# A change to a kernel

A Trainium2 kernel in raw Bass. Each change is traced through the code before it is run; then its result is given, and at the end why.

## The inputs

From the reference program:

~~~python
kernel_name = 'mk_adaln_ffn_d1_seqx_r4_78fc6b'
~~~

The reference program's inputs, by name, type and shape:

~~~text
x: float32 [32, 256, 256]
cond_512: float32 [32, 128]
L0_cond_k_aff_w: float32 [256, 128]
L0_cond_k_aff_b: float32 [256]
L0_cond_k_w: float32 [256, 256]
L0_cond_k_b: float32 [256]
L0_cond_o_aff_w: float32 [256, 128]
L0_cond_o_aff_b: float32 [256]
L0_cond_o_w: float32 [256, 256]
L0_cond_o_b: float32 [256]
L0_ffn_router_w: float32 [16, 256]
L0_ffn_gate_up_proj: float32 [16, 256, 512]
L0_ffn_down_proj: float32 [16, 256, 256]
L0_ffn_shared_gate_w: float32 [1024, 256]
L0_ffn_shared_up_w: float32 [1024, 256]
L0_ffn_shared_down_w: float32 [256, 1024]
~~~

## The kernel

This version passes the check below. Parts that the changes do not touch are left out, as marked.

~~~python
from contextlib import ExitStack
import concourse.bass as bass
from concourse import mybir
F32 = mybir.dt.float32
F32R = mybir.dt.float32r
BF16 = mybir.dt.bfloat16
I32 = mybir.dt.int32
ALU = mybir.AluOpType
ACT = mybir.ActivationFunctionType
AX = mybir.AxisListType
P = 128
BATCH, SEQ, F = 32, 256, 256
HEADS, D = 16, 16
EXPERTS, EF = 16, 256
SF = 1024
TOKENS = BATCH * SEQ
KT = F // P
CHUNK = 512
TILES = CHUNK // P
CB = CHUNK // SEQ
NCHUNK = TOKENS // CHUNK
Q = 4
PAIRS = 16
JT = SF // P
NMOD = 6
ROUTED = TOKENS // P + EXPERTS
LEAD = 7
SPLITS = 4
UNROLL = 10
TABLE = EXPERTS * TOKENS + ROUTED * P
EMPTY = TOKENS
UP_FIRST = 3
LATE_GU = 2
LATE_DOWN = 5
EXPERTS_IN = 16 * (2 * EXPERTS + 1)
EPS = 1e-8
SCALE = 1.0 / D ** 0.5
C_ID = 0
C_TRI = C_ID + P
C_PAR = C_TRI + P
C_REV = C_PAR + 2
C_BASE = C_REV + EXPERTS
C_STEP = C_BASE + EXPERTS
C_TILE = C_STEP + TOKENS // P
C_TOK = C_TILE + ROUTED
C_END = C_TOK + TILES
ARENA = UNROLL * 2 * F + 6 * F + UNROLL * F
def build_program(nc, xT, x, condT, k_affT, k_wT, k_b, o_affT, o_wT, bias_cols, routerT,
                  gate_up, down, sh_gateT, sh_upT, sh_downT, consts, out):
    demod_rows = nc.dram_tensor("demod_rows", [BATCH, F], F32).ap()
    slot_table = nc.dram_tensor("slot_table", [TABLE, 1], I32).ap()
    y_rows = nc.dram_tensor("y_rows", [TOKENS + 1, F], F32).ap()
    rows = nc.dram_tensor("routed_rows", [TOKENS + 1, 2 * F], F32).ap()
    ctx = ExitStack()
    with ctx:
        def sb(name, shape, dt=F32):
            return ctx.enter_context(nc.sbuf_tensor("sb_" + name, shape, dt))
        made = {}
        passed = {nc.sync: "loads_passed", nc.gpsimd: "indirect_passed"}
        def sem(name):
            if name not in made:
                made[name] = ctx.enter_context(nc.semaphore(name))
            return made[name]
        def wait(eng, name, n):
            if not isinstance(n, int) or n > 0:
                eng.wait_ge(sem(name), n)
            if not isinstance(n, int) and eng in passed:
                eng.sem_inc(sem(passed[eng]), 1)
        cst = sb("consts", [P, C_END])
        tri = sb("tri", [P, P], BF16)
# ... lines 71 to 110 left out
        keyT = part(32 * HEADS)
        val = part(2, PAIRS * 32)
        keysum = part(PAIRS * HEADS)
        sc = part(32, HEADS)
        probT = part(2, PAIRS * 32)
        ot = part(D, 32)
        att = part(HEADS * D)
# ... lines 118 to 176 left out
        before = part(ROUTED, EXPERTS)[0:1]
        weighed = part(ROUTED, EXPERTS)[0:1]
        bank = [ctx.enter_context(nc.psum_tensor(f"bank{i}", [P, 512], F32)) for i in range(8)]
        ps_gate, ps_up, ps_sh0, ps_sh1, ps_k, ps_s, ps_o, ps_t = bank
        row_banks = (ps_s, ps_o, ps_t, ps_sh1)
        HALF = P + EXPERTS
# ... lines 183 to 193 left out
        def gate_up_of(eng, i):
            at = eng.value_load(woff[0:1, bass.ds(i, 1)], min_val=0, max_val=(EXPERTS - 1) * KT * F)
            return gu_flat[:, bass.ds(at * 2, KT * 2 * EF)]
        @block.sync
        def _(sp):
# ... lines 199 to 229 left out
            def load_slots(g, u):
                at = sp.value_load(off[0:1, bass.ds(UNROLL * g + u, 1)], min_val=0, max_val=TABLE - P)
                wait(sp, f"res_out{u}", 16 * g)
                sp.dma_start(idx[:, u:u + 1], slot_table[bass.ds(at, P), :]).then_inc(sem(f"idx_in{u}"), 16)
            def load_slots_first():
                sp.wait_ge(sem("list_ready"), 2)
                sp.wait_ge(sem("slots_out"), 16 * TILES * NCHUNK)
                for u in range(LEAD):
                    load_slots(0, u)
            def load_wide(lo, k0=0, k1=KT):
                sp.dma_start(e_gu[:, bass.ds(lo, 1), k0:k1, :].rearrange("p e k f -> p (e k) f"),
                             gate_up[bass.ds(lo, 1), k0 * P:k1 * P, :].rearrange("e (k p) f -> p (e k) f", p=P))\
                    .then_inc(sem("expert_in"), 16)
            def load_deep(lo):
                sp.dma_start(e_down[:, bass.ds(lo, 1), :, :].rearrange("p e k f -> p (e k) f"),
                             down[bass.ds(lo, 1), :, :].rearrange("e (k p) f -> p (e k) f", p=P))\
                    .then_inc(sem("expert_in"), 16)
            def chunk(it, att_on, ffn_on, ahead, wide=False, deep=False):
                if ffn_on:
                    wait(sp, "base_out", 16 * (it - 1))
                    sp.dma_start(base[:, :, :], x[bass.ds((it - 1) * TILES, TILES), :, :].rearrange("t p f -> p t f"))\
                        .then_inc(sem("residual_in"), 16)
                if ahead:
                    wait(sp, "wkb_ready", it + 1)
                    sp.dma_start(demod_b[:, :, :],
                                 demod_rows[bass.ds((it + 1) * CB, CB), :].partition_broadcast(P))\
                        .then_inc(sem("demod_in"), 16)
                if ffn_on:
                    wait(sp, "ys_ready", TILES * it)
                    sp.dma_start(rows[bass.ds((it - 1) * CHUNK, CHUNK), 0:F].rearrange("(t p) f -> p t f", p=P),
                                 ys[:, :, :]).then_inc(sem("ys_out"), 16)
                    sp.dma_start(y_rows[bass.ds((it - 1) * CHUNK, CHUNK), :].rearrange("(t p) f -> p t f", p=P),
                                 ys[:, :, :]).then_inc(sem("ys_out"), 16)
                if ahead:
                    wait(sp, "proj_done", TILES * (it + 1))
                    sp.dma_start(xt[:, :, :], xT[bass.ds(it + 1, 1), :, :, :].rearrange("a p k t -> p (a k) t"))\
                        .then_inc(sem("xt_in"), 16)
                if wide:
                    load_wide(it)
                if deep:
                    load_deep(it)
                if not att_on:
                    sp.wait_ge(sem("y_done"), KT * NCHUNK)
                    load_deep(EXPERTS - LATE_DOWN)
                    sp.wait_ge(sem("up_done"), JT * (NCHUNK - 1) + 4)
                    load_wide(EXPERTS - 2)
                    load_deep(EXPERTS - 4)
                    load_deep(EXPERTS - 3)
                    load_slots_first()
                    sp.wait_ge(sem("up_done"), JT * (NCHUNK - 1) + 6)
                    load_wide(EXPERTS - 1, 0, 1)
                    load_deep(EXPERTS - 2)
                    sp.wait_ge(sem("up_done"), JT * NCHUNK)
                    load_wide(EXPERTS - 1, 1, 2)
                    load_deep(EXPERTS - 1)
                if ffn_on:
                    wait(sp, "base_ready", 2 * it)
                    sp.dma_start(rows[bass.ds((it - 1) * CHUNK, CHUNK), F:2 * F].rearrange("(t p) f -> p t f", p=P),
                                 base[:, :, :]).then_inc(sem("base_out"), 16)
# ... lines 289 to 304 left out
        def _(pool):
# ... lines 306 to 330 left out
            def gather(g, u):
                wait(pool, f"idx_in{u}", 16 * (g + 1))
                pool.indirect_dma_start(gat[:, u, :], None, rows[:, :],
                                        bass.IndirectOffsetOnAxis(idx[:, u:u + 1], 0), bounds_check=TOKENS, oob_is_err=False)\
                    .then_inc(sem(f"gat_in{u}"), 16)
            def gather_first(u):
                pool.indirect_dma_start(gat[:, u, 0:F], None, y_rows[:, :],
                                        bass.IndirectOffsetOnAxis(idx[:, u:u + 1], 0), bounds_check=TOKENS,
                                        oob_is_err=False).then_inc(sem(f"gat_in{u}"), 16)
            def gather_second(u):
                pool.indirect_dma_start(gat[:, u, F:2 * F], None, rows.rearrange("r (h f) -> (r h) f", h=2),
                                        bass.IndirectOffsetOnAxis(idx_half[:, u:u + 1], 0),
                                        bounds_check=2 * TOKENS + 1, oob_is_err=False)\
                    .then_inc(sem(f"late_in{u}"), 16)
# ... lines 345 to 350 left out
            def step(g, u, last_body):
                if not (last_body and u + LEAD >= UNROLL):
                    gather(g + (u + LEAD) // UNROLL, (u + LEAD) % UNROLL)
                scatter(g, u)
# ... lines 355 to 376 left out
        def _(pe):
            mm = nc.tensor.matmul
            cond = ot[:, :, :].rearrange("p d h -> p (d h)")[:, 0:BATCH]
            affo = sc[:, :, :].rearrange("p a b -> p (a b)")[:, 0:F]
            pe.wait_ge(sem("cond_in"), 48)
            for w in range(2 * KT):
                src = att[:, (w % KT) * P:(w % KT + 1) * P] if w < KT else affo[:, (w % KT) * P:(w % KT + 1) * P]
                last = mm(ps_k[:, w * BATCH:(w + 1) * BATCH], src, cond, start=True, stop=True)
            last.then_inc(sem("style_done"), 1)
            pe.wait_ge(sem("squares_ready"), 2)
            sq = kpad[:, :, :, :].rearrange("p h s d -> p (h s d)")
            w2 = val[:, :, :]
            for k in range(KT):
                last = mm(ps_s[0:BATCH, 0:F], sq[:, k * BATCH:(k + 1) * BATCH], w2[:, 0, k * F:(k + 1) * F],
                          start=(k == 0), stop=(k == KT - 1))
            last.then_inc(sem("sumsq_done"), 1)
            for o in range(KT):
                for k in range(KT):
                    last = mm(ps_o[:, o * BATCH:(o + 1) * BATCH], w2[:, 1, k * F + o * P:k * F + (o + 1) * P],
                              sq[:, (KT + k) * BATCH:(KT + k + 1) * BATCH], start=(k == 0), stop=(k == KT - 1))
            last.then_inc(sem("sumsq_done"), 1)
            pe.wait_ge(sem("demod_k"), 1)
            dk = sc[0:BATCH, :, :].rearrange("p a b -> p (a b)")
            for b in range(CB):
                last = mm(ps_t[:, b * F:(b + 1) * F], ident[0:BATCH, b:b + 1].to_broadcast([BATCH, P]),
                          dk[:, F:2 * F], start=(b == 0), stop=(b == CB - 1), skip_group_check=True)
            last.then_inc(sem("demod_spread"), 1)
            def project(it, t):
                if t == 0:
                    wait(pe, "wkb_ready", it + 1)
                    wait(pe, "xt_in", 16 * (it + 1))
                    wait(pe, "base_ready", 2 * (it - 1) - 1)
                for k in range(KT):
                    last = mm(ps_k[:, 0:F], xt[:, k, t * P:(t + 1) * P], wkb[:, t // (TILES // CB), k, :],
                              start=(k == 0), stop=(k == KT - 1))
                last.then_inc(sem("proj_done"), 1)
            def gram(it, t, ffn_on):
                wait(pe, "keysum_ready", TILES * it + t + 1)
                wait(pe, "s_taken", TILES * it + t)
                if t == 0 and ffn_on:
                    wait(pe, "ys_ready", TILES * it)
                pe.sem_inc(sem("products_passed"), 1)
                for pr in range(PAIRS):
                    for q in range(Q):
                        last = mm(ps_s[32 * q:32 * q + HEADS, 32 * pr:32 * pr + 32],
                                  keysum[32 * q:32 * q + 32, HEADS * pr:HEADS * (pr + 1)],
                                  keyT[32 * q:32 * q + 32, 32 * pr:32 * pr + 32],
                                  start=True, stop=True, tile_position=(32 * q, 32 * q), skip_group_check=True)
                last.then_inc(sem("gram_done"), 1)
            def attend(it, t):
                pe.wait_ge(sem("banks_set"), 2)
                wait(pe, "probT_ready", TILES * it + t + 1)
                wait(pe, "o_taken", TILES * it + t)
                for pr in range(PAIRS):
                    for q in range(Q):
                        last = mm(ps_o[32 * q:32 * q + HEADS, 32 * pr:32 * pr + 32],
                                  probT[32 * q:32 * q + 32, t % 2, 32 * pr:32 * pr + HEADS],
                                  val[32 * q:32 * q + 32, t % 2, 32 * pr:32 * pr + 32],
                                  start=True, stop=True, tile_position=(32 * q, 32 * q), skip_group_check=True)
                last.then_inc(sem("av_done"), 1)
            def turn(it, t):
                wait(pe, "att_ready", TILES * it + t + 1)
                if t == 0:
                    wait(pe, "ys_ready", TILES * it)
                    wait(pe, "rank_taken", it)
                wait(pe, "aT_lo_ready", TILES * it + t)
                for k in range(KT):
                    last = nc.tensor.transpose(ps_t[:, k * P:(k + 1) * P], att[:, k * P:(k + 1) * P], ident)
                last.then_inc(sem("turn_done"), 1)
            def out_linear(it):
                wait(pe, "aT_lo_ready", TILES * (it + 1))
                for o in range(KT):
                    bk = (ps_k, ps_t)[o]
                    cols = slice(o * P, (o + 1) * P)
                    for k in range(KT):
                        mm(bk[:, :], wo_hi[:, k, cols], aT_hi[:, k, :], start=(k == 0), stop=False)
                        mm(bk[:, :], wo_hi[:, k, cols], aT_lo[:, k, :], start=False, stop=False)
                        last = mm(bk[:, :], wo_lo[:, k, cols], aT_hi[:, k, :], start=False, stop=(k == KT - 1))
                    last.then_inc(sem("y_done"), 1)
            def product(bk, hi, lo, j, f):
                for k in range(KT):
                    if j == 0 and f is not None:
                        wait(pe, "y_lo_ready", KT * f + k + 1)
                    mm(bk[:, :], hi[:, j, k, :], y_hi[:, k, :], start=(k == 0), stop=False)
                    mm(bk[:, :], hi[:, j, k, :], y_lo[:, k, :], start=False, stop=False)
                    last = mm(bk[:, :], lo[:, j, k, :], y_hi[:, k, :], start=False, stop=(k == KT - 1))
                return last
            def shared_gate(f, j):
                if j == 0:
                    wait(pe, "y_hi_ready", KT * (f + 1))
                wait(pe, "silu_ready", JT * f + j)
                product(ps_gate, gate_hi, gate_lo, j, f).then_inc(sem("gate_done"), 1)
            def shared_up(f, j):
                wait(pe, "hid_ready", JT * f + j)
                product(ps_up, up_hi, up_lo, j, None).then_inc(sem("up_done"), 1)
            def shared_out(f, j):
                wait(pe, "hid_lo_ready", JT * f + j + 1)
                if j == 0:
                    wait(pe, "base_ready", 2 * f)
                    wait(pe, "ys_ready", TILES * (f + 1))
                for o, bk in ((1, ps_sh1), (0, ps_sh0)):
                    cols = slice(o * P, (o + 1) * P)
                    mm(bk[:, :], down_hi[:, j, cols], hid_hi[:, :], start=(j == 0), stop=False)
                    mm(bk[:, :], down_hi[:, j, cols], hid_lo[:, :], start=False, stop=False)
                    last = mm(bk[:, :], down_lo[:, j, cols], hid_hi[:, :], start=False, stop=(j == JT - 1))
                last.then_inc(sem("down_done"), 1)
            def turn_rows(f):
                wait(pe, "sharedT_ready", KT * (f + 1))
                for n, bk in summed:
                    for t in (2 * n, 2 * n + 1):
                        for o in range(KT):
                            last = nc.tensor.transpose(bk[:, (t % 2) * F + o * P:(t % 2) * F + (o + 1) * P],
                                                       sharedT[:, o, t * P:(t + 1) * P], ident)
                    last.then_inc(sem("rows_turned"), 1)
            def route_in(f):
                wait(pe, "yT_ready", KT * CB * (f + 1))
                wait(pe, "s_taken", TILES * (f + 1))
                wait(pe, "o_taken", TILES * (f + 1))
                for t in range(TILES):
                    if t == TILES - 1:
                        wait(pe, "sharedT_ready", KT * f - 1)
                    for k in range(KT):
                        last = mm(row_banks[t][:, k * P:(k + 1) * P + EXPERTS], yT[:, k, t * P:(t + 1) * P],
                                  turner[:, k * HALF:(k + 1) * HALF], start=(k == 0),
                                  stop=(k == KT - 1), skip_group_check=True)
                    last.then_inc(sem("yrow_done"), 1)
            def route_rank(f):
                wait(pe, "onehot_ready", f + 1)
                wait(pe, "ys_ready", TILES * f + 3)
                width = TILES * EXPERTS
                oh = onehot[:, :, :].rearrange("p t e -> p (t e)")
                at = 2 * HALF
                mm(ps_t[:, at:at + width], tri[:, :], oh, start=True, stop=False, skip_group_check=True)
                for t in range(TILES - 1):
                    lo = (t + 1) * EXPERTS
                    mm(ps_t[:, at + lo:at + width], ones[:, :], oh[:, 0:width - lo], start=False, stop=False,
                       skip_group_check=True)
                for t in range(TILES):
                    last = mm(ps_t[:, at + width:at + width + EXPERTS], ones[:, :], oh[:, t * EXPERTS:(t + 1) * EXPERTS],
                              start=False, stop=(t == TILES - 1), skip_group_check=True)
                last.then_inc(sem("rank_done"), 1)
            def narrow_products(it, j, ffn_on):
                if 1 <= j <= TILES:
                    gram(it, j - 1, ffn_on)
                if 1 <= j < TILES:
                    project(it, j)
            def chunk(it, att_on, ffn_on, first_ffn=False):
                f = it - 1
                for j in range(JT):
                    if ffn_on:
                        if j == 0:
                            route_in(f)
                            if not first_ffn:
                                turn_rows(f - 1)
                        shared_gate(f, j)
                    if att_on and j > UP_FIRST:
                        narrow_products(it, j, ffn_on)
                    if ffn_on:
                        shared_up(f, j)
                    if att_on and j <= UP_FIRST:
                        narrow_products(it, j, ffn_on)
                    if ffn_on:
                        if j == 1:
                            route_rank(f)
                        if j >= 1:
                            shared_out(f, j - 1)
                    if att_on:
                        if j == 0:
                            project(it, j)
                        if 2 <= j <= TILES + 1:
                            attend(it, j - 2)
                        if 3 <= j <= TILES + 2:
                            turn(it, j - 3)
                if att_on:
                    out_linear(it)
                if ffn_on:
                    shared_out(f, JT - 1)
            pe.wait_ge(sem("banks_set"), 2)
            pe.wait_ge(sem("wo_lo_ready"), 1)
            chunk(0, True, False)
            pe.wait_ge(sem("shared_in"), 96)
            pe.wait_ge(sem("weights_hi"), 3 * SPLITS)
            pe.wait_ge(sem("weights_lo"), 3 * SPLITS)
            chunk(1, True, True, True)
            with pe.Fori(2, NCHUNK) as it:
                chunk(it, True, True)
            chunk(NCHUNK, False, True)
            pe.wait_ge(sem("ys_ready"), TILES * NCHUNK)
            pe.wait_ge(sem("gat_in0"), 16)
            for k in range(KT):
                last = nc.tensor.transpose(bank[0][:, k * P:(k + 1) * P], gat[:, 0, k * P:(k + 1) * P], ident)
            last.then_inc(sem("rx_done"), 1)
            turn_rows(NCHUNK - 1)
            pe.wait_ge(sem("expert_in"), EXPERTS_IN)
            pe.wait_ge(sem("list_ready"), 2)
            dn_flat = e_down[:, :, :, :].rearrange("p e k f -> p (e k f)")
            def routed(g, u, first_body, last_body):
                i = UNROLL * g + u
                if not (last_body and u == UNROLL - 1):
                    n = u + 1
                    wait(pe, f"gat_in{n % UNROLL}", 16 * (g + 1 + n // UNROLL))
                    wait(pe, "rx_lo_ready", i)
                    for k in range(KT):
                        last = nc.tensor.transpose(bank[n % 2][:, k * P:(k + 1) * P],
                                                   gat[:, n % UNROLL, k * P:(k + 1) * P], ident)
                    last.then_inc(sem("rx_done"), 1)
                if first_body and u == 1:
                    pe.wait_ge(sem("base_ready"), 2 * NCHUNK)
                wait(pe, "rx_lo_ready", i + 1)
                wait(pe, "gu_lo_ready", i + 1)
                wait(pe, "rhid_ready", i - 1)
                for k in range(KT):
                    xk, wk_ = slice(k * P, (k + 1) * P), slice(k * 2 * EF, (k + 1) * 2 * EF)
                    for n, (xs, ws) in enumerate(((rx_hi, gu_hi), (rx_hi, gu_lo), (rx_lo, gu_hi))):
                        last = mm(bank[3 - u % 2][:, :], xs[:, u % 2, xk], ws[:, u % 2, wk_],
                                  start=(k == 0 and n == 0), stop=(k == KT - 1 and n == 2))
                last.then_inc(sem("rgu_done"), 1)
                if not (first_body and u < 2):
                    routed_down(i - 2, u)
                if not (first_body and u < 1):
                    routed_turn(i - 1, u - 1)
            def routed_down(i, u):
# ... lines 599 to 623 left out
        def _(act):
# ... lines 625 to 628 left out
            nc.scalar.activation(osum[:, 1, :], osum[:, 0, :], ACT.Sqrt).then_inc(sem("sqrt_o"), 1)
            def aT_copy(it, t):
                wait(act, "turn_done", TILES * it + t + 1)
                if t == 0:
                    wait(act, "y_done", KT * it)
                    wait(act, "mod_ready", it + 1)
                for k in range(KT):
                    ins = nc.scalar.activation(aT_hi[:, k, t * P:(t + 1) * P], ps_t[:, k * P:(k + 1) * P], ACT.Copy,
                                               scale=mod[:, KT + k, t // (TILES // CB):t // (TILES // CB) + 1])
                ins.then_inc(sem("aT_ready"), 1)
            def exps(it, t):
                wait(act, "s_taken", TILES * it + t + 1)
                nc.scalar.activation(sc[:, :, :], sc[:, :, :], ACT.Exp, scale=SCALE).then_inc(sem("exp_ready"), 1)
            def yT_copy(it):
                for o in range(KT):
                    wait(act, "y_done", KT * it + o + 1)
                    if o == 0:
                        wait(act, "up_done", JT * it)
                    for b in range(CB):
                        bk = (ps_k, ps_t)[o]
                        nc.scalar.activation(yT[:, o, b * SEQ:(b + 1) * SEQ], bk[:, b * SEQ:(b + 1) * SEQ],
                                             ACT.Identity, bias=biases[:, 2 * KT + o:2 * KT + o + 1],
                                             scale=mod[:, 2 * KT + o, b:b + 1]).then_inc(sem("yT_ready"), 1)
                for o in range(KT):
                    wait(act, "yT_ready", KT * CB * it + CB * (o + 1))
                    nc.scalar.activation(y_hi[:, o, :], yT[:, o, :], ACT.Copy).then_inc(sem("y_hi_ready"), 1)
# ... lines 655 to 659 left out
                    js = slice(n * JT // SPLITS, (n + 1) * JT // SPLITS)
                    for whole, hi in ((whole_gate, gate_hi), (whole_up, up_hi)):
                        nc.scalar.activation(hi[:, js, :, :].rearrange("p j k o -> p k j o"), whole[:, :, js, :],
                                             ACT.Copy)\
                            .then_inc(sem("weights_hi"), 1)
                    nc.scalar.activation(down_hi[:, js, :], whole_down[:, js, :], ACT.Copy)\
                        .then_inc(sem("weights_hi"), 1)
            def silus(f, j):
                wait(act, "gate_done", JT * f + j + 1)
                wait(act, "hid_ready", JT * f + j)
                nc.scalar.activation(silu[:, :], ps_gate[:, :], ACT.Silu).then_inc(sem("silu_ready"), 1)
            def hid_high(f, j):
                wait(act, "hid_ready", JT * f + j + 1)
                wait(act, "down_done", JT * f + j)
                nc.scalar.activation(hid_hi[:, :], hid[:, :], ACT.Copy).then_inc(sem("hid_hi_ready"), 1)
            def sharedT_copy(f):
                wait(act, "down_done", JT * (f + 1))
                wait(act, "ys_out", 32 * (f + 1))
                for o, bk in ((1, ps_sh1), (0, ps_sh0)):
                    nc.scalar.activation(sharedT[:, o, :], bk[:, :], ACT.Copy).then_inc(sem("sharedT_ready"), 1)
            def score_exp(f):
                wait(act, "top_ready", f + 1)
                nc.scalar.activation(expt[:, :], top[:, :], ACT.Exp, scale=-1.0).then_inc(sem("expt_ready"), 1)
            def ys_copy(f):
                wait(act, "score_ready", f + 1)
                wait(act, "rows_turned", 2 * f)
                for t in range(TILES):
                    wait(act, "yrow_done", TILES * f + t + 1)
                    nc.scalar.activation(ys[:, t, :].rearrange("p (k f) -> p k f", k=KT),
                                         row_banks[t][:, 0:2 * HALF].rearrange("p (k c) -> p k c", k=KT)[:, :, 0:P],
                                         ACT.Copy, scale=score[:, t:t + 1]).then_inc(sem("ys_ready"), 1)
            def chunk(it, att_on, ffn_on):
                f = it - 1
                for j in range(JT):
                    if ffn_on:
                        if j == 0:
                            score_exp(f)
                        silus(f, j)
                        if j == 0:
                            ys_copy(f)
                    if att_on and 1 <= j <= TILES:
                        exps(it, j - 1)
                    if ffn_on:
                        hid_high(f, j)
                    if att_on and 3 <= j <= TILES + 2:
                        aT_copy(it, j - 3)
                if att_on:
                    yT_copy(it)
                if ffn_on and att_on:
                    sharedT_copy(f)
            weight_high()
            chunk(0, True, False)
            act.wait_ge(sem("filled"), 64)
            chunk(1, True, True)
            with act.Fori(2, NCHUNK) as it:
                chunk(it, True, True)
            chunk(NCHUNK, False, True)
            def gu_high(i, u, weights):
                wait(act, "rgu_done", i - 1)
                act.sem_inc(sem("weights_passed"), 1)
                nc.scalar.activation(gu_hi[:, u % 2, :], weights, ACT.Copy).then_inc(sem("gu_hi_ready"), 1)
            def rx_high(i, u):
                wait(act, "rx_done", i + 1)
                wait(act, "rgu_done", i - 1)
                nc.scalar.activation(rx_hi[:, u % 2, :], bank[u % 2][:, 0:KT * P], ACT.Copy)\
                    .then_inc(sem("rx_hi_ready"), 1)
            def routed(g, u, first_body, last_body):
                i = UNROLL * g + u
                if not (last_body and u == UNROLL - 1):
                    rx_high(i + 1, u + 1)
                ahead = not (last_body and u >= UNROLL - 2)
                if ahead:
                    weights = gate_up_of(act, i + 2)
                wait(act, "rgu_done", i + 1)
                wait(act, "rhid_ready", i - 1)
                nc.scalar.activation(rsilu[:, u % 2, :], bank[3 - u % 2][:, 0:EF], ACT.Silu)\
                    .then_inc(sem("rsilu_ready"), 1)
                if ahead:
                    gu_high(i + 2, u + 2, weights)
                if not (first_body and u < 1):
                    rhT_copy(i - 1, u - 1)
            def rhT_copy(i, u):
# ... lines 742 to 760 left out
        def _(dve):
# ... lines 762 to 817 left out
            def modulate(it, first_chunk=False):
# ... lines 819 to 833 left out
                ins.then_inc(sem("wkb_ready"), 1)
            def keys(it, t):
                wait(dve, "proj_done", TILES * it + t + 1)
                wait(dve, "keyT_ready", TILES * it + t)
                for s in range(2):
                    v.scalar_tensor_tensor(kpad[:, :, s, :], ps_k[:, 0:F].rearrange("p (h d) -> p h d", h=HEADS),
                                           parity[:, s:s + 1],
                                           bias_kp[:, s, :].rearrange("p (h d) -> p h d", h=HEADS),
                                           ALU.mult, ALU.add).then_inc(sem("k_taken"), 1)
                wait(dve, "k_taken", 2 * (TILES * it + t + 1))
                wait(dve, "gram_done", TILES * it + t)
                wait(dve, "val_ready", TILES * it + t)
                v.transpose(keyT[:, :].rearrange("p (t h) -> p h t", h=HEADS),
                            kpad[:, :, :, :].rearrange("p h s d -> p h (s d)")).then_inc(sem("keyT_ready"), 1)
                wait(dve, "keyT_ready", TILES * it + t + 1)
                pairs = keyT[:, :].rearrange("p (r s h) -> p r s h", s=2, h=HEADS)
                v.tensor_tensor(keysum[:, :].rearrange("p (r h) -> p r h", h=HEADS), pairs[:, :, 0, :],
                                pairs[:, :, 1, :], ALU.add).then_inc(sem("keysum_ready"), 1)
            def values(it, t):
                wait(dve, "keyT_ready", TILES * it + t + 1)
                wait(dve, "av_done", TILES * it + t - 1)
                v.transpose(val[:, t % 2, :], keyT[:, :]).then_inc(sem("val_ready"), 1)
            def soft(it, t):
                wait(dve, "gram_done", TILES * it + t + 1)
                wait(dve, "s_taken", TILES * it + t)
                scores = ps_s[:, :].rearrange("p (a b) -> p a b", b=HEADS)
                v.tensor_reduce(rowmax[:, :], scores, AX.X, ALU.max).then_inc(sem("max_ready"), 1)
                wait(dve, "max_ready", TILES * it + t + 1)
                wait(dve, "probT_ready", TILES * it + t)
                v.tensor_tensor(sc[:, :, :], scores, rowmax[:, :].unsqueeze(2).to_broadcast([P, 32, HEADS]),
                                ALU.subtract).then_inc(sem("s_taken"), 1)
            def soft_turn(it, t):
                wait(dve, "exp_ready", TILES * it + t + 1)
                wait(dve, "av_done", TILES * it + t - 1)
                v.transpose(probT[:, t % 2, :], sc[:, :, :].rearrange("p a b -> p (a b)"))\
                    .then_inc(sem("probT_ready"), 1)
                v.tensor_reduce(z[:, :], sc[:, :, :], AX.X, ALU.add).then_inc(sem("z_ready"), 1)
                wait(dve, "z_ready", TILES * it + t + 1)
                v.transpose(zT[:, :], z[:, :]).then_inc(sem("zT_ready"), 1)
                wait(dve, "zT_ready", TILES * it + t + 1)
                v.reciprocal(rz[:, t % 2, :], zT[:, 0:HEADS]).then_inc(sem("rz_ready"), 1)
            def normalise(it, t):
                wait(dve, "av_done", TILES * it + t + 1)
                wait(dve, "att_ready", TILES * it + t)
                v.transpose(ot[:, :, :], ps_o[:, :].rearrange("p (t d) -> p d t", d=D)).then_inc(sem("o_taken"), 1)
                wait(dve, "o_taken", TILES * it + t + 1)
                wait(dve, "rz_ready", TILES * it + t + 1)
                wait(dve, "turn_done", TILES * it + t)
                v.tensor_tensor(att[:, :].rearrange("p (h d) -> p h d", h=HEADS),
                                ot[:, :, 0:HEADS].rearrange("p d h -> p h d"),
                                rz[:, t % 2, :].unsqueeze(2).to_broadcast([P, HEADS, D]), ALU.mult)\
                    .then_inc(sem("att_ready"), 1)
            def att_low(it, t):
                wait(dve, "aT_ready", TILES * it + t + 1)
                if t == 0:
                    wait(dve, "y_done", KT * it)
                for k in range(KT):
                    cols = slice(t * P, (t + 1) * P)
                    ins = v.scalar_tensor_tensor(aT_lo[:, k, cols], ps_t[:, k * P:(k + 1) * P],
                                                 mod[:, KT + k, t // (TILES // CB):t // (TILES // CB) + 1],
                                                 aT_hi[:, k, cols].bitcast(F32), ALU.mult, ALU.subtract)
                ins.then_inc(sem("aT_lo_ready"), 1)
            def split_y(f):
                for o in range(KT):
                    wait(dve, "y_hi_ready", KT * f + o + 1)
                    v.tensor_tensor(y_lo[:, o, :], yT[:, o, :], y_hi[:, o, :].bitcast(F32), ALU.subtract)\
                        .then_inc(sem("y_lo_ready"), 1)
            def hidden(f, j):
                wait(dve, "up_done", JT * f + j + 1)
                wait(dve, "silu_ready", JT * f + j + 1)
                wait(dve, "hid_hi_ready", JT * f + j)
                wait(dve, "hid_lo_ready", JT * f + j)
                v.tensor_tensor(hid[:, :], ps_up[:, :], silu[:, :], ALU.mult).then_inc(sem("hid_ready"), 1)
            def hid_low(f, j):
                wait(dve, "hid_hi_ready", JT * f + j + 1)
                wait(dve, "down_done", JT * f + j)
                v.tensor_tensor(hid_lo[:, :], hid[:, :], hid_hi[:, :].bitcast(F32), ALU.subtract)\
                    .then_inc(sem("hid_lo_ready"), 1)
            def per_tile(a):
                return a.unsqueeze(2).to_broadcast([P, TILES, EXPERTS])
            def per_expert(a):
                return a.unsqueeze(1).to_broadcast([P, TILES, EXPERTS])
# ... lines 916 to 934 left out
            def score_of(f):
                wait(dve, "expt_ready", f + 1)
                wait(dve, "ys_ready", TILES * f)
                v.tensor_scalar(ex1[:, :], expt[:, :], 1.0, None, ALU.add).then_inc(sem("ex1_ready"), 1)
                wait(dve, "ex1_ready", f + 1)
                v.reciprocal(score[:, :], ex1[:, :]).then_inc(sem("score_ready"), 1)
            def place(f, first_chunk):
                width, at = TILES * EXPERTS, 2 * HALF
                wait(dve, "rank_done", f + 1)
                wait(dve, "count_ready", f + 1)
                v.tensor_tensor(rank[:, :, :], ps_t[:, at:at + width].rearrange("p (t e) -> p t e", e=EXPERTS),
                                per_expert(count[:, :]), ALU.add).then_inc(sem("rank_ready"), 1)
                wait(dve, "rank_ready", f + 1)
                v.tensor_tensor(count[:, :], count[:, :], ps_t[:, at + width:at + width + EXPERTS], ALU.add)\
                    .then_inc(sem("count_ready"), 1)
                wait(dve, "count_ready", f + 2)
                v.tensor_tensor(slotsel[:, :, :], rank[:, :, :], onehot[:, :, :], ALU.mult)\
                    .then_inc(sem("rank_taken"), 1)
                wait(dve, "rank_taken", f + 1)
                v.tensor_reduce(slotf[:, :], slotsel[:, :, :], AX.X, ALU.add).then_inc(sem("slotf_ready"), 1)
                wait(dve, "slotf_ready", f + 1)
                if not first_chunk:
                    wait(dve, "slots_out", 16 * TILES * f)
                    wait(dve, "tokid_ready", f)
                    v.tensor_scalar(tokid[:, :], tokid[:, :], float(CHUNK), None, ALU.add)\
                        .then_inc(sem("tokid_ready"), 1)
                wait(dve, "tokid_ready", f + 1)
                v.tensor_copy(slot[:, :], slotf[:, :]).then_inc(sem("slot_ready"), 1)
            def sum_rows(f):
                wait(dve, "residual_in", 16 * (f + 1))
                for turned, (n, bk) in enumerate(summed):
                    wait(dve, "rows_turned", 2 * f + turned + 1)
                    v.tensor_tensor(base[:, 2 * n:2 * n + 2, :], bk[:, :].rearrange("p (t f) -> p t f", f=F),
                                    base[:, 2 * n:2 * n + 2, :], ALU.add).then_inc(sem("base_ready"), 1)
            step = [0]
            def link(ins):
                step[0] += 1
                ins.then_inc(sem("list_step"), 1)
                dve.wait_ge(sem("list_step"), step[0])
            numbers = cst[0:1, C_TILE:C_TILE + ROUTED]
            def list_tiles(j):
                if j == 1:
                    dve.wait_ge(sem("count_ready"), NCHUNK + 1)
                    NK = TOKENS // P
                    link(v.tensor_tensor(held[:, :], count[0:1, :], cst[0:1, C_BASE:C_BASE + EXPERTS], ALU.subtract))
                    link(v.tensor_tensor(more[:, :, :], held[:, :].unsqueeze(2).to_broadcast([1, EXPERTS, NK]),
                                         cst[0:1, C_STEP:C_STEP + NK].unsqueeze(1).to_broadcast([1, EXPERTS, NK]),
                                         ALU.is_gt))
                    link(v.tensor_reduce(ntile[:, :], more[:, :, :], AX.X, ALU.add))
                    link(v.memset(held[:, :], 1.0))
                    link(v.tensor_tensor_scan(tend[:, :], held[:, :], ntile[:, :], 0.0, ALU.mult, ALU.add))
                if j == 2:
                    link(v.tensor_tensor(before[:, :, :], tend[:, :].unsqueeze(1).to_broadcast([1, ROUTED, EXPERTS]),
                                         numbers.unsqueeze(2).to_broadcast([1, ROUTED, EXPERTS]), ALU.is_le))
                if j == 3:
                    link(v.tensor_reduce(which[:, :], before[:, :, :], AX.X, ALU.add))
                    link(v.tensor_tensor(weighed[:, :, :], before[:, :, :],
                                         ntile[:, :].unsqueeze(1).to_broadcast([1, ROUTED, EXPERTS]), ALU.mult))
                if j == 4:
                    link(v.tensor_reduce(first[:, :], weighed[:, :, :], AX.X, ALU.add))
                    link(v.tensor_tensor(within[:, :], numbers, first[:, :], ALU.subtract))
                    link(v.tensor_scalar(within[:, :], within[:, :], float(P), None, ALU.mult))
                    link(v.scalar_tensor_tensor(offf[:, :], which[:, :], float(TOKENS), within[:, :], ALU.mult,
                                                ALU.add))
                    v.tensor_copy(off[:, :], offf[:, :]).then_inc(sem("list_ready"), 1)
                    link(v.tensor_scalar(wofff[:, :], which[:, :], float(EXPERTS - 1), float(KT * F), ALU.min,
                                         ALU.mult))
                    v.tensor_copy(woff[:, :], wofff[:, :]).then_inc(sem("list_ready"), 1)
            def chunk(it, att_on, ffn_on, first_ffn=False):
                f = it - 1
                if att_on:
                    modulate(it, not ffn_on)
                if ffn_on:
                    split_y(f)
                    choose(f)
                    if not first_ffn:
                        sum_rows(f - 1)
                    score_of(f)
                for j in range(JT):
                    if ffn_on and j <= UP_FIRST:
                        hidden(f, j)
                    if att_on:
                        if 1 <= j <= TILES:
                            soft(it, j - 1)
                            values(it, j - 1)
                        if j < TILES:
                            keys(it, j)
                    if ffn_on and j > UP_FIRST:
                        hidden(f, j)
                    if att_on and 1 <= j <= TILES:
                        soft_turn(it, j - 1)
                    if ffn_on and j == 1:
                        place(f, first_ffn)
                    if ffn_on:
                        hid_low(f, j)
                    if att_on and 2 <= j <= TILES + 1:
                        normalise(it, j - 2)
                    if att_on and 3 <= j <= TILES + 2:
                        att_low(it, j - 3)
                    if not att_on:
                        list_tiles(j)
            v.memset(ps_s[:, :], 0.0).then_inc(sem("banks_set"), 1)
            v.memset(ps_o[:, :], 0.0).then_inc(sem("banks_set"), 1)
            chunk(0, True, False)
            dve.wait_ge(sem("filled"), 64)
            chunk(1, True, True, True)
            with dve.Fori(2, NCHUNK) as it:
                chunk(it, True, True)
            chunk(NCHUNK, False, True)
            def gu_low(i, u, weights):
                wait(dve, "gu_hi_ready", i + 1)
                v.tensor_tensor(gu_lo[:, u % 2, :], weights, gu_hi[:, u % 2, :].bitcast(F32), ALU.subtract)\
                    .then_inc(sem("gu_lo_ready"), 1)
            def rx_low(i, u):
                wait(dve, "rx_hi_ready", i + 1)
                v.tensor_tensor(rx_lo[:, u % 2, :], bank[u % 2][:, 0:KT * P], rx_hi[:, u % 2, :].bitcast(F32),
                                ALU.subtract).then_inc(sem("rx_lo_ready"), 1)
            def rhidden(g, u, first_body, last_body):
                i = UNROLL * g + u
                if not (last_body and u == UNROLL - 1):
                    rx_low(i + 1, u + 1)
                ahead = not (last_body and u >= UNROLL - 2)
                if ahead:
                    weights = gate_up_of(dve, i + 2)
                wait(dve, "rgu_done", i + 1)
                wait(dve, "rsilu_ready", i + 1)
                wait(dve, "rh_done", i - 1)
                v.tensor_tensor(rhid[:, u % 2, :], bank[3 - u % 2][:, EF:2 * EF], rsilu[:, u % 2, :], ALU.mult)\
                    .then_inc(sem("rhid_ready"), 1)
                if not (first_body and u < 2):
                    result(i - 2, u - 2, g if u >= 2 else g - 1)
                if ahead:
                    gu_low(i + 2, u + 2, weights)
            def result(i, u, g):
                wait(dve, "rdown_done", i + 1)
                if isinstance(i, int) and i < LEAD:
                    dve.wait_ge(sem(f"late_in{u}"), 16)
                wait(dve, f"res_out{u % UNROLL}", 16 * g)
# ... lines 1073 to 1088 left out
NAMES = ["xT", "x", "condT", "k_affT", "k_wT", "k_b", "o_affT", "o_wT", "bias_cols", "routerT",
# ... lines 1090 to 1102 left out
def kernel(x, cond_512, L0_cond_k_aff_w, L0_cond_k_aff_b, L0_cond_k_w, L0_cond_k_b, L0_cond_o_aff_w,
# ... lines 1104 to 1123 left out
    for name in NAMES:
        a = np.ascontiguousarray(data[name])
        arrays["in_" + name] = a
        args.append(nc.dram_tensor("in_" + name, a.shape, mybir.dt.from_np(a.dtype), kind="ExternalInput").ap())
    out = nc.dram_tensor("out_rows", (TOKENS, F), F32, kind="ExternalOutput").ap()
# ... lines 1129 to 1132 left out
~~~

## The check

Each version is built for the chip and then run in the instruction-level simulator with its race detector on. The run must end, and the outputs must be finite and agree with the reference within bounds. A version can fail by a data race, a semaphore race, a deadlock, NaN or inf, wrong values, a read of memory that it has not written, or a refusal by the build. The simulator fills memory that was never written with NaN and refuses most reads of bytes that still belong to an earlier tile.

## Change 1, to the kernel above

~~~diff
--- before.py
+++ after.py
@@ -22,6 +22,7 @@
 Q = 4
 PAIRS = 16
 JT = SF // P
+HALF_PAIRS = PAIRS // 2
 NMOD = 6
 ROUTED = TOKENS // P + EXPERTS
 LEAD = 7
@@ -29,7 +30,6 @@
 UNROLL = 10
 TABLE = EXPERTS * TOKENS + ROUTED * P
 EMPTY = TOKENS
-UP_FIRST = 3
 LATE_GU = 2
 LATE_DOWN = 5
 EXPERTS_IN = 16 * (2 * EXPERTS + 1)
@@ -410,30 +410,34 @@
                     last = mm(ps_k[:, 0:F], xt[:, k, t * P:(t + 1) * P], wkb[:, t // (TILES // CB), k, :],
                               start=(k == 0), stop=(k == KT - 1))
                 last.then_inc(sem("proj_done"), 1)
-            def gram(it, t, ffn_on):
-                wait(pe, "keysum_ready", TILES * it + t + 1)
-                wait(pe, "s_taken", TILES * it + t)
-                if t == 0 and ffn_on:
-                    wait(pe, "ys_ready", TILES * it)
-                pe.sem_inc(sem("products_passed"), 1)
-                for pr in range(PAIRS):
+            def gram(it, t, half, ffn_on):
+                if half == 0:
+                    wait(pe, "keysum_ready", TILES * it + t + 1)
+                    wait(pe, "s_taken", TILES * it + t)
+                    if t == 0 and ffn_on:
+                        wait(pe, "ys_ready", TILES * it)
+                    pe.sem_inc(sem("products_passed"), 1)
+                for pr in range(half * HALF_PAIRS, (half + 1) * HALF_PAIRS):
                     for q in range(Q):
                         last = mm(ps_s[32 * q:32 * q + HEADS, 32 * pr:32 * pr + 32],
                                   keysum[32 * q:32 * q + 32, HEADS * pr:HEADS * (pr + 1)],
                                   keyT[32 * q:32 * q + 32, 32 * pr:32 * pr + 32],
                                   start=True, stop=True, tile_position=(32 * q, 32 * q), skip_group_check=True)
-                last.then_inc(sem("gram_done"), 1)
-            def attend(it, t):
-                pe.wait_ge(sem("banks_set"), 2)
-                wait(pe, "probT_ready", TILES * it + t + 1)
-                wait(pe, "o_taken", TILES * it + t)
-                for pr in range(PAIRS):
+                if half == 1:
+                    last.then_inc(sem("gram_done"), 1)
+            def attend(it, t, half):
+                if half == 0:
+                    pe.wait_ge(sem("banks_set"), 2)
+                    wait(pe, "probT_ready", TILES * it + t + 1)
+                    wait(pe, "o_taken", TILES * it + t)
+                for pr in range(half * HALF_PAIRS, (half + 1) * HALF_PAIRS):
                     for q in range(Q):
                         last = mm(ps_o[32 * q:32 * q + HEADS, 32 * pr:32 * pr + 32],
                                   probT[32 * q:32 * q + 32, t % 2, 32 * pr:32 * pr + HEADS],
                                   val[32 * q:32 * q + 32, t % 2, 32 * pr:32 * pr + 32],
                                   start=True, stop=True, tile_position=(32 * q, 32 * q), skip_group_check=True)
-                last.then_inc(sem("av_done"), 1)
+                if half == 1:
+                    last.then_inc(sem("av_done"), 1)
             def turn(it, t):
                 wait(pe, "att_ready", TILES * it + t + 1)
                 if t == 0:
@@ -515,11 +519,6 @@
                     last = mm(ps_t[:, at + width:at + width + EXPERTS], ones[:, :], oh[:, t * EXPERTS:(t + 1) * EXPERTS],
                               start=False, stop=(t == TILES - 1), skip_group_check=True)
                 last.then_inc(sem("rank_done"), 1)
-            def narrow_products(it, j, ffn_on):
-                if 1 <= j <= TILES:
-                    gram(it, j - 1, ffn_on)
-                if 1 <= j < TILES:
-                    project(it, j)
             def chunk(it, att_on, ffn_on, first_ffn=False):
                 f = it - 1
                 for j in range(JT):
@@ -529,24 +528,58 @@
                             if not first_ffn:
                                 turn_rows(f - 1)
                         shared_gate(f, j)
-                    if att_on and j > UP_FIRST:
-                        narrow_products(it, j, ffn_on)
+                    if att_on:
+                        if j == 0:
+                            project(it, 0)
+                        if j == 1:
+                            gram(it, 0, 0, ffn_on)
+                        if j == 2:
+                            gram(it, 1, 0, ffn_on)
+                        if j == 3:
+                            attend(it, 0, 1)
+                        if j == 4:
+                            attend(it, 1, 0)
+                            turn(it, 0)
+                        if j == 5:
+                            gram(it, 3, 1, ffn_on)
+                        if j == 6:
+                            attend(it, 3, 0)
+                        if j == 7:
+                            turn(it, 3)
                     if ffn_on:
                         shared_up(f, j)
-                    if att_on and j <= UP_FIRST:
-                        narrow_products(it, j, ffn_on)
+                    if att_on:
+                        if j == 1:
+                            gram(it, 0, 1, ffn_on)
+                            project(it, 1)
+                        if j == 2:
+                            gram(it, 1, 1, ffn_on)
+                            project(it, 2)
+                        if j == 3:
+                            gram(it, 2, 0, ffn_on)
+                        if j == 4:
+                            attend(it, 1, 1)
+                        if j == 5:
+                            attend(it, 2, 0)
+                            turn(it, 1)
+                        if j == 6:
+                            attend(it, 3, 1)
+                            turn(it, 2)
                     if ffn_on:
                         if j == 1:
                             route_rank(f)
                         if j >= 1:
                             shared_out(f, j - 1)
                     if att_on:
-                        if j == 0:
-                            project(it, j)
-                        if 2 <= j <= TILES + 1:
-                            attend(it, j - 2)
-                        if 3 <= j <= TILES + 2:
-                            turn(it, j - 3)
+                        if j == 2:
+                            attend(it, 0, 0)
+                        if j == 3:
+                            gram(it, 2, 1, ffn_on)
+                            project(it, 3)
+                        if j == 4:
+                            gram(it, 3, 0, ffn_on)
+                        if j == 5:
+                            attend(it, 2, 1)
                 if att_on:
                     out_linear(it)
                 if ffn_on:
@@ -691,18 +724,31 @@
             def chunk(it, att_on, ffn_on):
                 f = it - 1
                 for j in range(JT):
+                    if att_on and j == 4:
+                        exps(it, 2)
                     if ffn_on:
                         if j == 0:
                             score_exp(f)
                         silus(f, j)
                         if j == 0:
                             ys_copy(f)
-                    if att_on and 1 <= j <= TILES:
-                        exps(it, j - 1)
+                    if att_on:
+                        if j == 4:
+                            aT_copy(it, 0)
+                        if j == 7:
+                            aT_copy(it, 3)
                     if ffn_on:
                         hid_high(f, j)
-                    if att_on and 3 <= j <= TILES + 2:
-                        aT_copy(it, j - 3)
+                    if att_on:
+                        if j == 1:
+                            exps(it, 0)
+                        if j == 2:
+                            exps(it, 1)
+                        if j == 5:
+                            exps(it, 3)
+                            aT_copy(it, 1)
+                        if j == 6:
+                            aT_copy(it, 2)
                 if att_on:
                     yT_copy(it)
                 if ffn_on and att_on:
@@ -1011,26 +1057,50 @@
                         sum_rows(f - 1)
                     score_of(f)
                 for j in range(JT):
-                    if ffn_on and j <= UP_FIRST:
+                    if att_on and j == 0:
+                        keys(it, 0)
+                    if att_on and j == 2:
+                        soft_turn(it, 0)
+                    if att_on and j == 4:
+                        soft(it, 2)
+                        values(it, 2)
+                        keys(it, 3)
+                    if ffn_on:
                         hidden(f, j)
                     if att_on:
-                        if 1 <= j <= TILES:
-                            soft(it, j - 1)
-                            values(it, j - 1)
-                        if j < TILES:
-                            keys(it, j)
-                    if ffn_on and j > UP_FIRST:
-                        hidden(f, j)
-                    if att_on and 1 <= j <= TILES:
-                        soft_turn(it, j - 1)
+                        if j == 1:
+                            soft(it, 0)
+                            values(it, 0)
+                            keys(it, 1)
+                        if j == 2:
+                            soft(it, 1)
+                            values(it, 1)
+                            keys(it, 2)
+                        if j == 3:
+                            soft_turn(it, 1)
+                        if j == 5:
+                            soft(it, 3)
+                            values(it, 3)
                     if ffn_on and j == 1:
                         place(f, first_ffn)
                     if ffn_on:
                         hid_low(f, j)
-                    if att_on and 2 <= j <= TILES + 1:
-                        normalise(it, j - 2)
-                    if att_on and 3 <= j <= TILES + 2:
-                        att_low(it, j - 3)
+                    if att_on:
+                        if j == 2:
+                            normalise(it, 0)
+                        if j == 4:
+                            soft_turn(it, 2)
+                            normalise(it, 1)
+                            att_low(it, 0)
+                        if j == 5:
+                            soft_turn(it, 3)
+                            att_low(it, 1)
+                            normalise(it, 2)
+                        if j == 6:
+                            att_low(it, 2)
+                            normalise(it, 3)
+                        if j == 7:
+                            att_low(it, 3)
                     if not att_on:
                         list_tiles(j)
             v.memset(ps_s[:, :], 0.0).then_inc(sem("banks_set"), 1)
~~~

### Trace

1. The diff, hunk by hunk.
   - Constants: `HALF_PAIRS = 8` is added and `UP_FIRST` removed.
   - PE `gram`, `attend`: each is split into `half` 0 (pairs 0..7) and 1 (pairs 8..15), on `ps_s` and `ps_o`. The waits move to half 0, and `gram_done`/`av_done` to half 1.
   - PE `narrow_products` is removed, and PE `chunk` gets an explicit placement of `project`, `gram`, `attend`, `turn`.
   - ACT `chunk`: `exps` and `aT_copy` are re-placed (`sc`, `ps_t`, `aT_hi`).
   - DVE `chunk`: `keys`, `soft`, `values`, `soft_turn`, `normalise`, `att_low` and `hidden` are re-placed.

2. Is every product still issued exactly once, half 0 before half 1?
   - PE order with both flags on: j0 gate0, project0, up0. j1 gate1, gram(0,0), up1, gram(0,1), project1, rank, out0. j2 gate2, gram(1,0), up2, gram(1,1), project2, out1, attend(0,0). j3 gate3, attend(0,1), up3, gram(2,0), out2, gram(2,1), project3.
   - j4 gate4, attend(1,0), turn0, up4, attend(1,1), out3, gram(3,0). j5 gate5, gram(3,1), up5, attend(2,0), turn1, out4, attend(2,1). j6 gate6, attend(3,0), up6, attend(3,1), turn2, out5. j7 gate7, turn3, up7, out6. Then out_linear, out7.
   - The totals are four grams, attends, projects and turns, so every per-chunk count stays 4, `products_passed` included.

3. Can another party touch `ps_s`, `keyT` or `keysum` between gram halves?
   - `soft` waits `gram_done` TILES*it+t+1, raised only by the last matmul of half 1. `keys(t+1)` waits `gram_done` TILES*it+t+1 before it overwrites `keyT` and `keysum`.
   - Half 0 waits `s_taken` TILES*it+t, so the old scores have been read. The Trainium skill says matmuls complete in program order, so the single increment covers both halves.
   - For `ps_o`, `normalise` waits `av_done` and the next half 0 waits `o_taken`. The halves hold no new overlap.

4. Do the interleaved groups disturb `has_written` bits or collide inside a bank? The Trainium skill says a starting matmul clears the bits of its bank and quadrants. The narrow products are start and stop in one, each q in its own quadrant and row tile. The work between halves is in `ps_gate`, `ps_up`, `ps_sh0/1`, `ps_k` or `ps_t`. The accumulation open across j is in `ps_sh0/1`, untouched by gram or attend. The row tile for a given quadrant of `ps_s` is always the same.

5. project0 now precedes up0: is `ps_k` free?
   - Its last users are `yT_copy(it-1)` and possibly `turn_rows` (the list `summed` is left out). gate0 precedes it and waits `y_hi_ready` KT*(f+1), which ACT raises after `yT_ready`, so `ps_k` has been read.
   - The wait `base_ready` 2*(it-1)-1 remains inside `project`. sum_rows(f-1) precedes keys0 and hidden0 on DVE, so that wait needs nothing later.
   - project1 follows gram(0,·), whose `keysum_ready` wait shows keys0 has taken `ps_k`. project2 follows gram 1, and project3 follows gram(2,0) in the same way.

6. DVE order: j0 keys0, hidden0, low0. j1 hidden1, soft0, values0, keys1, place, low1. j2 soft_turn0, hidden2, soft1, values1, keys2, low2, normalise0. j3 hidden3, soft_turn1, low3. j4 soft2, values2, keys3, hidden4, low4, soft_turn2, normalise1, att_low0. j5 hidden5, soft3, values3, low5, soft_turn3, att_low1, normalise2. j6 hidden6, low6, att_low2, normalise3. j7 hidden7, low7, att_low3.
   - ACT: exps0 after hid_high1, exps1 after hid_high2, exps2 before silu4, aT0 before hid_high4, exps3 and aT1 after hid_high5, aT2 after hid_high6, aT3 before hid_high7.

7. Does a cycle arise in the early trips?
   - keys0 waits project0, which stands before up0 and so needs no hidden0. soft0 follows hidden1 and needs gram(0,1), after up1, which waits `hid_ready` 8f+1 from hidden0. keys1 needs project1, next on PE.
   - low1 needs hid_high1, which needs `down_done` 8f+1 from out0, which needs only low0.
   - soft_turn0 needs exps0, behind hid_high1. hidden2 needs up2, behind gram(1,0), which needs keys1 and soft0. All of these are earlier.

8. normalise0 stands at the end of DVE j2 while attend(0,1) is in PE j3: a cycle?
   - attend(0,1) is preceded by out1 (needs low1), attend(0,0) (`probT_ready` 4it+1 from soft_turn0) and gate3 (`silu_ready` 8f+3). silu2 waits `hid_ready` 8f+2, which is hidden1. None needs normalise0 or hidden3, so `av_done` 4it+1 arrives.

9. Middle trips.
   - soft2 needs gram(2,1): after out2, which needs low2. keys3 needs project3. hidden4 needs up4, behind attend(1,0) (soft_turn1, normalise0) and turn0 (`att_ready` 4it+1, `rank_taken` it from place). silu4 follows exps2, which needs soft2, ahead of hidden4.
   - low4 needs out3, behind attend(1,1). normalise1 needs that attend and turn0. att_low0 needs aT0.
   - hidden5 needs gram(3,1) and up5; keys3 and soft2 gave `keysum_ready` 4it+4 and `s_taken` 4it+3.
   - low5 needs hid_high5 and out4, behind attend(2,0) (soft_turn2, normalise1) and turn1 (`aT_lo_ready` 4it+1 from att_low0). att_low1 needs aT1 behind exps3, which needs soft3, done.

10. Last trips.
   - hidden6 needs up6, behind attend(3,0): `probT_ready` 4it+4 and `o_taken` 4it+3, from soft_turn3 and normalise2, both in j5. low6 needs out5, behind turn2 (normalise2, att_low1). att_low2 needs aT2.
   - hidden7 needs up7, behind turn3: normalise3 and att_low2. low7 needs out6. att_low3 needs aT3, and out_linear needs `aT_lo_ready` 4(it+1), with out6 already issued. The chain closes without a loop.

11. Chunk 0 drops the FFN links. normalise0 needs attend(0,1), ahead of gram(2,0). turn0 ahead of attend(1,1) needs normalise0. exps3 precedes aT1 and needs soft3, which needs gram 3, ahead of turn1 on PE. Chunk 16 has `att_on` False, so its PE, ACT and DVE orders are unchanged.

12. Shared slots.
   - `sc`: soft1, soft2, soft3 follow soft_turn0, 1, 2, each having waited `z_ready`.
   - `probT`, `val`: writes wait `av_done` TILES*it+t-1. For attend(3), no wait on `val_ready` 4it+4 is printed before it, but values3 precedes low5 and soft_turn3 on DVE, a strict FIFO by the Trainium skill, and PE waits the later transpose's `probT_ready`.
   - `rz[0]`: normalise0 (j2) reads before soft_turn2 (j4) writes. `rz[1]`: normalise1 (j4) before soft_turn3 (j5). `rz_ready` is waited before each read.
   - `ps_t`: aT_copy, then att_low via `aT_ready`, then the next turn via `aT_lo_ready`. place's reads end before `rank_taken`. These are ordered.

13. Removed names: every printed use of `UP_FIRST` and `narrow_products` goes with the diff. The left-out lines hold the arena layout and `choose`, neither of which names a moved instruction in view.

14. Weighing: no fault follows from the traced waits. The riskiest new access is project0 into `ps_k` before up0, closed by gate0's `y_hi_ready` wait and the kept `base_ready` wait. The riskiest placement is normalise0 against attend(0,1), closed in step 8. The forecast is a pass, with residual risk in left-out lines.

Verdict before the run: it passes the check (chance of passing: 88 in 100).

### Result

The version passed the check. It also gave the right result on a Trainium2 chip.

## Why change 1 passed

A near version deadlocked:

~~~text
DeadlockException: Deadlock detected!
simulate(): machine quiescent with 48 timeline(s) still parked — deadlock:
  core 0 I-1133: parked on SemWait { wait: SyncWait { sync_type: semaphore, id: 179, ant_name: Some("probT_ready"), wait_mode: sem_ge_imm, wait_value: Some(1), wait_reg: None }, receive_overhead_ns: 29 }
  core 0 I-4690: parked on SemWait { wait: SyncWait { sync_type: semaphore, id: 178, ant_name: Some("s_taken"), wait_mode: sem_ge_imm, wait_value: Some(2), wait_reg: None }, receive_overhead_ns: 8 }
[cut]
~~~

From that version to this one:

~~~diff
--- before.py
+++ after.py
@@ -1060,4 +1060,6 @@
                     if att_on and j == 0:
                         keys(it, 0)
+                    if att_on and j == 2:
+                        soft_turn(it, 0)
                     if att_on and j == 4:
                         soft(it, 2)
@@ -1073,5 +1075,4 @@
                         if j == 2:
                             soft(it, 1)
-                            soft_turn(it, 0)
                             values(it, 1)
                             keys(it, 2)
~~~

The near version broke at the handoff between `soft` and `soft_turn` on the Vector queue. `soft(it, t)` holds `wait(dve, "probT_ready", TILES * it + t)` before it overwrites `sc`. Only `soft_turn(it, t - 1)` can supply that count, on the same queue. So each `soft_turn` must be issued before the next `soft`.

In the passing version `if att_on and j == 2: soft_turn(it, 0)` stands ahead of `soft(it, 1)`. Later, `soft_turn(it, 1)` at j 3 precedes `soft(it, 2)` at j 4, and `soft_turn(it, 2)` at j 4 precedes `soft(it, 3)` at j 5.

The near version put `soft_turn(it, 0)` after `soft(it, 1)`. In chunk 0 `soft(0, 1)` then waits for `probT_ready` 1, and its supplier sits behind it. The message shows I-1133 parked on that value, likely either this Vector wait or `attend(0, 0, 0)`, which asks for the same count. I-4690, parked on `s_taken` 2, is likely ScalarE's `exps(0, 1)`, which needs the increment at the end of `soft(0, 1)`.

The rule comes from the code's waits plus one in-order queue, which the Trainium skill states for VectorE. The kernel before the change issued `soft_turn(it, j - 1)` in j 1 to 4, after that j's `soft(it, j - 1)` and before the next j's `soft`, which kept the order there.

The trace in hindsight. No traced order fails, but the deciding wait was never quoted. Step 12 noted that "soft1, soft2, soft3 follow soft_turn0, 1, 2", for the bytes of `sc` only; step 7 tested the first trips without the `probT_ready` wait inside `soft`.

Step 7 is false at "needs only low0": `shared_out(f, 0)` also waits `base_ready` 2f and `ys_ready` 4(f+1), and stands behind `route_rank` on the queue. Step 4 is false at "always the same": `route_in` also writes `ps_s`, through `row_banks`, with all 128 rows; the first gram's `ys_ready` wait orders it.

Step 13 rested on left-out lines, `choose` among them. The result settles the deadlock doubts in the simulator, and the chip run gave the right result.

To carry over. When software-pipelined steps are re-placed on one engine's queue, check for each wait whether its supplier is on that same queue and, if so, is issued earlier, as `soft_turn(it, t - 1)` must be before `soft(it, t)`.
